# Moving the layer-norm apply and the expert residual accumulation from the Vector engine to GpSimd and ScalarE

A Trainium2 kernel in raw Bass, reviewed for correctness before it was run.

## The reference

~~~python
import numpy as np
import jax
import jax.numpy as jnp
def _softmax(x, axis=-1):
    return jax.nn.softmax(x, axis=axis)
def _gelu(x):
    return jax.nn.gelu(x, approximate=True)
def _silu(x):
    return jax.nn.silu(x)
def _sigmoid(x):
    return jax.nn.sigmoid(x)
def _layernorm(x, axis=-1, eps=1e-05):
    m = jnp.mean(x, axis=axis, keepdims=True)
    v = jnp.var(x, axis=axis, keepdims=True)
    return (x - m) / jnp.sqrt(v + eps)
def _scatter_add(tgt, idx, src, axis=0):
    return tgt.at[idx].add(src)
def _segment_sum(src, seg, n):
    return jax.ops.segment_sum(src, seg, n)
kernel_name = 'mk_xattn_ffn_d2_seqx_r8_38605a'
def setup_inputs(seed: int=0):
    np.random.seed(seed)
    _w = jnp.asarray
    def _rec_inputs():
        import jax
        import jax.numpy as jnp
        _rk = jax.random.key(seed)
        x = -0.000125 + 0.9999 * jax.random.normal(jax.random.fold_in(_rk, 1), (4, 256, 256), jnp.float32)
        _lenS = 256 - jax.random.randint(jax.random.fold_in(_rk, 7), (4,), 0, max(1, 256 // 4) + 1, jnp.int32)
        _lenS2 = 1601 - jax.random.randint(jax.random.fold_in(_rk, 8), (4,), 0, max(1, 1601 // 4) + 1, jnp.int32)
        _ctx_2048P = jax.random.normal(jax.random.fold_in(_rk, 11), (4, 16, 256), jnp.float32)
        _ctx_2048c = jax.random.dirichlet(jax.random.fold_in(_rk, 511), 0.3 * jnp.ones((16,), jnp.float32), (4, 1601))
        _ctx_2048t = jnp.einsum('bsk,bkd->bsd', _ctx_2048c, _ctx_2048P)
        _ctx_2048t = _ctx_2048t * jax.lax.rsqrt(jnp.mean(jnp.square(_ctx_2048t)) + 1e-12) * 0.953939
        ctx_2048 = -0.000514642 + 1.00011 * (_ctx_2048t + 0.3 * jax.random.normal(jax.random.fold_in(_rk, 611), (4, 1601, 256), jnp.float32))
        _validS = jnp.arange(256)[None, :] < _lenS[:, None]
        _validS2 = jnp.arange(1601)[None, :] < _lenS2[:, None]
        _causal = jnp.tril(jnp.ones((256, 256), dtype=bool))
        mask_BxS2_bk0 = jnp.logical_not(jnp.broadcast_to(_validS2[:, :], (4, 1601)))
        return (x, ctx_2048, mask_BxS2_bk0)
    x, ctx_2048, mask_BxS2_bk0 = _rec_inputs()
    def _L0_xattn_setup():
        import jax, jax.numpy as jnp
        import numpy as np
        key = jax.random.key(seed)
        k1, k2, k3 = jax.random.split(key, 3)
        B, S, D, M = (8, 256, 256, 128)
        hidden_states = jax.random.normal(k1, (B, S, D), dtype=jnp.float32)
        memory_tokens = jax.random.normal(k2, (B, M, D), dtype=jnp.float32)
        memory_mask = jax.random.randint(k3, (B, M), 0, 2).astype(jnp.bool_)
        return {'hidden_states': hidden_states, 'memory_tokens': memory_tokens, 'memory_mask': memory_mask}
    _L0_xattn_all = _L0_xattn_setup()
    _L0_xattn_in = {k: v for k, v in _L0_xattn_all.items() if k in ()}
    del _L0_xattn_all
    def _L0_ffn_setup():
        import jax, jax.numpy as jnp
        import numpy as np
        B, T, D = (4, 256, 256)
        E = 8
        K = 2
        F = 1024 // (E // 2)
        key = jax.random.key(seed)
        ks = jax.random.split(key, 5)
        s_in = 1.0 / np.sqrt(D)
        s_mid = 1.0 / np.sqrt(F)
        x = jax.random.normal(ks[0], (B, T, D), dtype=jnp.float32)
        Wr = jax.random.normal(ks[1], (D, E), dtype=jnp.float32) * s_in
        Wg = jax.random.normal(ks[2], (E, D, F), dtype=jnp.float32) * s_in
        Wu = jax.random.normal(ks[3], (E, D, F), dtype=jnp.float32) * s_in
        Wd = jax.random.normal(ks[4], (E, F, D), dtype=jnp.float32) * s_mid
        return {'x': x, 'Wr': Wr, 'Wg': Wg, 'Wu': Wu, 'Wd': Wd}
    _L0_ffn_all = _L0_ffn_setup()
    _L0_ffn_in = {k: v for k, v in _L0_ffn_all.items() if k in ('Wr', 'Wg', 'Wu', 'Wd')}
    del _L0_ffn_all
    def _L1_xattn_setup():
        import jax, jax.numpy as jnp
        import numpy as np
        key = jax.random.key(seed)
        k = jax.random.split(key, 6)
        B, S, D, NKV = (4, 512, 256, 64)
        inv = D ** (-0.5)
        return {'x': jax.random.normal(k[0], (B, S, D), jnp.float32), 'W_qkv': jax.random.normal(k[1], (3 * D, D), jnp.float32) * inv, 'W_o': jax.random.normal(k[2], (D, D), jnp.float32) * inv, 'beta_q': jnp.array(1.0, jnp.float32), 'beta_k': jnp.array(1.0, jnp.float32), 'gate': jnp.array(0.0, jnp.float32), 'log_tau': jnp.array(0.0, jnp.float32), 'K_mem': jax.random.normal(k[3], (B, NKV, D), jnp.float32), 'V_mem': jax.random.normal(k[4], (B, NKV, D), jnp.float32), 'clip_k': 54}
    _L1_xattn_all = _L1_xattn_setup()
    _L1_xattn_in = {k: v for k, v in _L1_xattn_all.items() if k in ('W_qkv', 'W_o', 'beta_q', 'beta_k', 'gate', 'log_tau')}
    del _L1_xattn_all
    def _L1_ffn_setup():
        import jax, jax.numpy as jnp
        import numpy as np
        EPS = 1e-05
        def activation_quant(x):
            scale = 127.0 / jnp.clip(jnp.max(jnp.abs(x), axis=-1, keepdims=True), EPS, None)
            return jnp.clip(jnp.round(x * scale), -128.0, 127.0) / scale
        def weight_quant(w):
            scale = 1.0 / jnp.clip(jnp.mean(jnp.abs(w)), EPS, None)
            return jnp.clip(jnp.round(w * scale), -1.0, 1.0) / scale
        def bitlinear(x, w):
            xq = x + jax.lax.stop_gradient(activation_quant(x) - x)
            wq = w + jax.lax.stop_gradient(weight_quant(w) - w)
            return jnp.einsum('bsd,hd->bsh', xq, wq)
        key = jax.random.key(seed)
        k1, k2, k3 = jax.random.split(key, 3)
        B, S, D, H = (4, 256, 256, 1024)
        x = jax.random.normal(k1, (B, S, D), dtype=jnp.float32)
        w1 = jax.random.normal(k2, (H, D), dtype=jnp.float32) * 0.02
        w2 = jax.random.normal(k3, (D, H), dtype=jnp.float32) * 0.02
        return {'x': x, 'w1': w1, 'w2': w2}
    _L1_ffn_all = _L1_ffn_setup()
    _L1_ffn_in = {k: v for k, v in _L1_ffn_all.items() if k in ('w1', 'w2')}
    del _L1_ffn_all
    return {'x': x, 'ctx_2048': ctx_2048, 'mask_BxS2_bk0': mask_BxS2_bk0, 'L0_ffn_Wr': _L0_ffn_in['Wr'], 'L0_ffn_Wg': _L0_ffn_in['Wg'], 'L0_ffn_Wu': _L0_ffn_in['Wu'], 'L0_ffn_Wd': _L0_ffn_in['Wd'], 'L1_xattn_W_qkv': _L1_xattn_in['W_qkv'], 'L1_xattn_W_o': _L1_xattn_in['W_o'], 'L1_xattn_beta_q': _L1_xattn_in['beta_q'], 'L1_xattn_beta_k': _L1_xattn_in['beta_k'], 'L1_xattn_gate': _L1_xattn_in['gate'], 'L1_xattn_log_tau': _L1_xattn_in['log_tau'], 'L1_ffn_w1': _L1_ffn_in['w1'], 'L1_ffn_w2': _L1_ffn_in['w2']}
def reference(x, ctx_2048, mask_BxS2_bk0, L0_ffn_Wr, L0_ffn_Wg, L0_ffn_Wu, L0_ffn_Wd, L1_xattn_W_qkv, L1_xattn_W_o, L1_xattn_beta_q, L1_xattn_beta_k, L1_xattn_gate, L1_xattn_log_tau, L1_ffn_w1, L1_ffn_w2):
    import jax
    import jax.numpy as jnp
    def _L0_xattn_ref(hidden_states, memory_tokens, memory_mask):
        import jax, jax.numpy as jnp
        import numpy as np
        B, S, D = hidden_states.shape
        scale = 1.0 / jnp.sqrt(jnp.asarray(D, hidden_states.dtype))
        scores = jnp.einsum('bsd,bmd->bsm', hidden_states, memory_tokens) * scale
        neg_inf = jnp.asarray(-1e+30, scores.dtype)
        scores = jnp.where(memory_mask[:, None, :], scores, neg_inf)
        attn = jax.nn.softmax(scores, axis=-1)
        readout = jnp.einsum('bsm,bmd->bsd', attn, memory_tokens)
        valid_b = jnp.any(memory_mask, axis=-1)
        out = jnp.where(valid_b[:, None, None], readout, jnp.zeros_like(readout))
        return out
    def _L0_ffn_ref(x, Wr, Wg, Wu, Wd):
        import jax, jax.numpy as jnp
        import numpy as np
        B, T, D = (4, 256, 256)
        E = 8
        K = 2
        F = 1024 // (E // 2)
        probs = jax.nn.softmax(x @ Wr, axis=-1)
        topk_w, topk_idx = jax.lax.top_k(probs, K)
        topk_w = topk_w / jnp.sum(topk_w, axis=-1, keepdims=True)
        output = jnp.zeros_like(x)
        for i in range(E):
            sel = topk_idx == i
            w_i = jnp.sum(topk_w * sel.astype(x.dtype), axis=-1, keepdims=True)
            h = jax.nn.silu(x @ Wg[i]) * (x @ Wu[i])
            e_out = h @ Wd[i]
            output = output + w_i * e_out
        return output
    def _L1_xattn_ref(x, W_qkv, W_o, beta_q, beta_k, gate, log_tau, K_mem, V_mem, clip_k):
        import jax, jax.numpy as jnp
        import numpy as np
        D = x.shape[-1]
        scale = D ** (-0.5)
        qkv = x @ W_qkv.T
        Q = qkv[..., :D]
        alpha = jax.nn.sigmoid(gate)
        tau = jnp.exp(log_tau)
        coef = (alpha * beta_q + (1.0 - alpha) * beta_k) * scale * tau
        scores = coef * jnp.einsum('bsd,bnd->bsn', Q, K_mem)
        scores = scores - jnp.max(scores, axis=-1, keepdims=True)
        thr = jax.lax.top_k(scores, clip_k)[0][..., -1:]
        scores = jnp.where(scores < thr, -jnp.inf, scores)
        att = jax.nn.softmax(scores, axis=-1)
        out = jnp.einsum('bsn,bnd->bsd', att, V_mem)
        return out @ W_o.T
    def _L1_ffn_ref(x, w1, w2):
        import jax, jax.numpy as jnp
        import numpy as np
        EPS = 1e-05
        def activation_quant(x):
            scale = 127.0 / jnp.clip(jnp.max(jnp.abs(x), axis=-1, keepdims=True), EPS, None)
            return jnp.clip(jnp.round(x * scale), -128.0, 127.0) / scale
        def weight_quant(w):
            scale = 1.0 / jnp.clip(jnp.mean(jnp.abs(w)), EPS, None)
            return jnp.clip(jnp.round(w * scale), -1.0, 1.0) / scale
        def bitlinear(x, w):
            xq = x + jax.lax.stop_gradient(activation_quant(x) - x)
            wq = w + jax.lax.stop_gradient(weight_quant(w) - w)
            return jnp.einsum('bsd,hd->bsh', xq, wq)
        h = bitlinear(x, w1)
        h = jax.nn.gelu(h, approximate=False)
        return bitlinear(h, w2)
    x = x + _L0_xattn_ref(_layernorm(x, axis=-1), ctx_2048, mask_BxS2_bk0)
    x = x + _L0_ffn_ref(_layernorm(x, axis=-1), L0_ffn_Wr, L0_ffn_Wg, L0_ffn_Wu, L0_ffn_Wd)
    x = x + _L1_xattn_ref(_layernorm(x, axis=-1), L1_xattn_W_qkv, L1_xattn_W_o, L1_xattn_beta_q, L1_xattn_beta_k, L1_xattn_gate, L1_xattn_log_tau, ctx_2048, ctx_2048, 54)
    x = x + _L1_ffn_ref(_layernorm(x, axis=-1), L1_ffn_w1, L1_ffn_w2)
    return x
_drawn_inputs = setup_inputs
def setup_inputs(seed=0):
    import zlib
    import numpy as np
    out = dict(_drawn_inputs(seed))
    spreads = {}
    factors = {}
    for name, (base, spread) in spreads.items():
        noise = np.random.default_rng([zlib.crc32(name.encode()), seed]).standard_normal(out[name].shape)
        drawn = base * np.exp(spread * noise) if base else spread * noise
        out[name] = jnp.asarray(drawn.astype(out[name].dtype))
    for name, factor in factors.items():
        out[name] = (out[name] * factor).astype(out[name].dtype)
    return out
~~~

## The kernel before

This version passed the check below.

Parts that the change does not touch are left out, as marked.

~~~python
from contextlib import ExitStack
import numpy as np
import concourse.bass as bass
from concourse import mybir
F32 = mybir.dt.float32
F32R = mybir.dt.float32r
BF16 = mybir.dt.bfloat16
U8 = mybir.dt.uint8
U32 = mybir.dt.uint32
ALU = mybir.AluOpType
ACT = mybir.ActivationFunctionType
AX = mybir.AxisListType
P = 128
B, S, D = 4, 256, 256
M = 1601
E = 8
F = 256
H4 = 1024
TOPK = 54
KC = D // P
NT = B * S // P
TB = S // P
EPS = 1e-5
SCALE = float(D) ** -0.5
NEG = -1.6e31
BELOW_ALL = -3.0e38
MAGIC = 12582912.0
KCHUNKS = [(0, 402), (402, 400), (802, 400), (1202, 399)]
NKC = len(KCHUNKS)
NMC = -(-M // P)
MROWS = [min(P, M - P * m) for m in range(NMC)]
UNITS = [[m for m in range(4 * u, 4 * u + 4) if m < NMC] for u in range(-(-NMC // 4))]
NU = len(UNITS)
HALF = -(-M // 2)
ROUNDS_H = -(-TOPK // 8)
ROUNDS_L = -(-(TOPK // 2) // 8)
RW = 2 * HALF
NK, NV, NGS, NG, NWD = 5, 5, 2, 3, 3
NHID, NPT = 3, 3
LA = 2
# ... lines 41 to 49 left out
def build():
# ... lines 51 to 59 left out
    def finish(t):
        while ("cut", t) not in s:
            fill(1)
    def norm(l, b):
        return [("stats", l, b), ("rstd", l, b), ("norm", l, b)]
    def columns(l, b):
# ... lines 66 to 104 left out
    def ffn(t):
        return [[("st4", t), ("rs4", t)], [("xq", t)], [("q4", t), ("q4e", t)],
                [("up", t, 0), ("gelu", t, 0), ("up", t, 1), ("gelu", t, 1)], [("gq", t)],
                [("h4T", t), ("h4e", t)], [("dn", t), ("fin", t)], [("store", t)]]
    def experts(b, tiles, extra, fills):
        chains = [(ffn(t), i) for i, t in enumerate(tiles)]
        s.extend([("router", b), ("rt1", b)])
        for e in range(E):
            s.extend([("G", b, e), ("silu", b, e), ("U", b, e), ("mul", b, e)])
            split(E * b + e + LA)
            if e:
                for i in range(TB):
                    s.extend([("down", b, e - 1, i), ("upd", b, e - 1, i)])
            else:
                s.extend([("egap", b), ("rt2", b)])
            for chain, late in chains:
                if 0 <= e - late < E - 1:
                    s.extend(chain[e - late])
            s.extend(extra.get(e, []))
            fill(fills)
        for i in range(TB):
            s.extend([("down", b, E - 1, i), ("upd", b, E - 1, i)])
        for chain, late in chains:
            for group in chain[E - late:] if late else chain[E - 1:]:
                s.extend(group)
    s.extend([("mask", 0)] + norm(1, 0) + columns(1, 0) + norm(1, 1))
    for n in range(LA):
        split(n)
    s.extend([("mask", 1)])
    scores1(0, 0, columns(1, 1))
    s.append(("wrs",))
    values(1, (0, 1), 0, [("r1", 0)])
    s.extend(norm(2, 0))
    scores1(1, 0, columns(2, 0))
    s.extend([("mask", 2), ("coef_e",), ("coef",), ("wload", 1)])
    experts(0, (), {1: [("wqa", 1)], 2: [("wqs", 1), ("wqb", 1)], 3: [("wload", 2)], 5: [("wqa", 2)],
                    6: [("wqs", 2), ("wqb", 2)]}, 0)
    s.extend(norm(3, 0) + norm(1, 2))
    values(1, (2, 3), 1, [("r1", 1)])
    s.extend(columns(3, 0))
# ... lines 145 to 192 left out
STEPS = build()
AT = {step: i for i, step in enumerate(STEPS)}
assert len(AT) == len(STEPS)
def count(*ops):
    return {step: n + 1 for n, step in enumerate(step for step in STEPS if step[0] in ops)}
COUNT = {op: count(op) for op in {step[0] for step in STEPS}}
def n(op, *key):
    return COUNT[op][(op, *key)]
T_USE = {step: i for i, step in enumerate(step for step in STEPS if step[0] in ("xT", "pT", "q4", "h4T"))}
S_USE = {step: i for i, step in enumerate(step for step in STEPS if step[0] in ("s1", "s3", "up"))}
O_USE = {}
for _step in STEPS:
    if _step[0] in ("router", "wqs", "down", "qT", "wo", "dn"):
        O_USE[_step] = len(O_USE)
    elif _step[0] == "pvm" and _step[3] == 0:
        for _o in ([0] if _step[1] == 1 else range(KC)):
            O_USE[("acc", _step[1], _step[2], _o)] = len(O_USE)
T_BY, S_BY, O_BY = list(T_USE), list(S_USE), list(O_USE)
PT_USE = {step[1:]: i for i, step in enumerate(step for step in STEPS if step[0] == "pT")}
PT_BY = list(PT_USE)
XN_BY = [step[1:] for step in STEPS if step[0] == "norm"]
XN_USE = {k: i for i, k in enumerate(XN_BY)}
XT_BY = [step[1:] for step in STEPS if step[0] == "xT" and step[1] != 2]
XT_USE = {k: i for i, k in enumerate(XT_BY)}
K_BY = [(int(step[0][1]), step[1] // 2, step[2]) for step in STEPS if step[0] in ("s1", "s3") and step[1] % 2 == 0]
V_BY = [((1, step[2] // 2, step[3]) if step[1] == 1 else (3, step[2], step[3])) for step in STEPS
        if step[0] == "pvm" and (step[1] == 3 or step[2] % 2 == 0)]
G_BY = [(b, e) for b in range(B) for e in range(E)]
K_USE = {k: i for i, k in enumerate(K_BY)}
V_USE = {k: i for i, k in enumerate(V_BY)}
def last_use_k(l, b, c):
    return ("s%d" % l, 2 * b + 1, c)
def last_use_v(l, a, g):
    return ("pvm", l, 2 * a + 1 if l == 1 else a, g)
def build_loads():
    loads = []
    for i, k in enumerate(K_BY):
        free = AT[last_use_k(*K_BY[i - NK])] if i >= NK else -1
        loads.append((free, AT[("s%d" % k[0], 2 * k[1], k[2])], ("k", *k)))
    for i, k in enumerate(V_BY):
        free = AT[last_use_v(*V_BY[i - NV])] if i >= NV else -1
        loads.append((free, AT[("pvm", k[0], 2 * k[1] if k[0] == 1 else k[1], k[2])], ("v", *k)))
# ... lines 235 to 240 left out
LOADS = build_loads()
def two_layers(nc, x, ctx, ctxT, mask, Wr, Wg, Wu, Wd, WqT, WoT, beta_q, beta_k, gate, log_tau, w1T, w2T, out):
    es = ExitStack()
    with es:
        def sb(name, shape, dt=F32):
            return es.enter_context(nc.sbuf_tensor(name, shape, dt))
        def sem(name):
            return es.enter_context(nc.semaphore(name))
# ... lines 249 to 256 left out
        fold = sb("fold", [P, 2, RW])
        x_res = sb("x_res", [P, NT, D])
        xn = sb("xn", [P, 2, TB, D])
        xT = sb("xT", [P, 2, KC, S])
        xT_hi = sb("xT_hi", [P, KC, S], F32R)
        xT_lo = sb("xT_lo", [P, KC, S], F32R)
        pT = sb("pT", [P, NPT, 4, P])
        qT = sb("qT", [P, KC, S])
        aT = sb("aT", [P, KC, P])
        hid = sb("hid", [P, NHID, 2, S])
        wq_sb = sb("wq_sb", [P, KC, D])
        wo_sb = sb("wo_sb", [P, KC, D])
        wr_raw = sb("wr_raw", [P, KC, E])
        wr_hi = sb("wr_hi", [P, KC, E], F32R)
        wr_lo = sb("wr_lo", [P, KC, E], F32R)
        w1q = sb("w1q", [P, KC, H4], BF16)
        w2q = sb("w2q", [P, H4 // P, D], BF16)
        mask_u8 = sb("mask_u8", [P, M], U8)
        mask_add = sb("mask_add", [P, 2, RW], BF16)
        xn4 = sb("xn4", [P, 2, D])
        xq = sb("xq", [P, 2, D], BF16)
        xqT = sb("xqT", [P, 2, KC, P], BF16)
        gel = sb("gel", [P, 2, H4])
        gel_q = sb("gel_q", [P, 2, H4], BF16)
        gelT = sb("gelT", [P, 2, H4], BF16)
        fin = sb("fin", [P, 2, D])
        ident = sb("ident", [P, P])
        ident_b = sb("ident_b", [P, P], BF16)
        ones = sb("ones", [P, P])
        iota8 = sb("iota8", [P, E])
        minus_half = sb("minus_half", [P, TB])
        bn = sb("bn", [P, 2, TB, 6])
        mv = sb("mv", [P, 2, TB, 2])
        var_eps = sb("var_eps", [P, 2, TB])
        rstd = sb("rstd", [P, 2, TB])
        bn4 = sb("bn4", [P, 2, 6])
        mv4 = sb("mv4", [P, 2, 2])
        var4 = sb("var4", [P, NT])
        rstd4 = sb("rstd4", [P, NT])
# ... lines 296 to 328 left out
        def bank(name):
            return es.enter_context(nc.psum_tensor(name, [P, 512], F32))
# ... lines 331 to 333 left out
        G_bank, U_bank = bank("G"), bank("U")
        x_in = [sem(f"x_in{b}") for b in range(B)]
        k_in = [sem(f"k_in{i}") for i in range(NK)]
        v_in = [sem(f"v_in{i}") for i in range(NV)]
        gu_in = [sem(f"gu_in{i}") for i in range(NGS)]
        wd_in = [sem(f"wd_in{i}") for i in range(NWD)]
        fixed_in, wr_in, small_in, mask_in, w_in = (sem(k) for k in ("fixed_in", "wr_in", "small_in", "mask_in", "w_in"))
        stored = [sem("stored0"), sem("stored1")]
        consts, pool_link = sem("consts"), sem("pool_link")
        lo_done, rstd_done, rs4_done = (sem(k) for k in ("lo_done", "rstd_done", "rs4_done"))
        hi_done, mask_done, xTe_done, pTe_done, exp1_done = (
            sem(k) for k in ("hi_done", "mask_done", "xTe_done", "pTe_done", "exp1_done"))
        silu_done, egap_done, coef_e_done, qTe_done, s3e_done = (
            sem(k) for k in ("silu_done", "egap_done", "coef_e_done", "qTe_done", "s3e_done"))
        exp3_done, aTe_done, gelu_done = (sem(k) for k in ("exp3_done", "aTe_done", "gelu_done"))
        xT_done, s1_done, pT_done, pvm_done, router_done = (
            sem(k) for k in ("xT_done", "s1_done", "pT_done", "pvm_done", "router_done"))
        G_done, U_done, down_done, wqs_done, qT_done = (
            sem(k) for k in ("G_done", "U_done", "down_done", "wqs_done", "qT_done"))
        s3_done, wo_done, q4_done, up_done, h4T_done, dn_done = (
            sem(k) for k in ("s3_done", "wo_done", "q4_done", "up_done", "h4T_done", "dn_done"))
        dve_link = sem("dve_link")
        stats_done, norm_done, xTlo_done, s1e_done, max1_done, r1_done, x1_done = (
            sem(k) for k in ("stats_done", "norm_done", "xTlo_done", "s1e_done", "max1_done", "r1_done", "x1_done"))
        rt1_done, rt2_done, rout_taken, mul_done, upd_done, coef_done = (
            sem(k) for k in ("rt1_done", "rt2_done", "rout_taken", "mul_done", "upd_done", "coef_done"))
        wrs_done, wqa_done, wqb_done, wsum_taken, thr_done, cut_done, topmax_done = (
            sem(k) for k in ("wrs_done", "wqa_done", "wqb_done", "wsum_taken", "thr_done", "cut_done", "topmax_done"))
        x3_done, st4_done, xq_done, q4e_done, gq_done, h4e_done, fin_done = (
            sem(k) for k in ("x3_done", "st4_done", "xq_done", "q4e_done", "gq_done", "h4e_done", "fin_done"))
        block = es.enter_context(nc.Block())
        mask = mask.bitcast(U8).rearrange("(b m) -> b m", b=B)
        def t_bank(step):
            return T_bank[T_USE[step] % 2]
        def s_bank(step):
            return S_bank[S_USE[step] % 2]
        def o_bank(step):
            return O_bank[O_USE[step] % 2]
        def acc(l, t, o=0):
# ... lines 373 to 377 left out
        def last_x_update(eng, l, b, t):
# ... lines 379 to 382 left out
            elif l == 3:
                eng.wait_ge(upd_done, n("upd", b, E - 1, t % TB))
        @block.sync
        def _(sp):
            x_v = x.rearrange("(t p) d -> p t d", p=P)
            sp.dma_start(x_res[:, 0:2, :], x_v[:, 0:2, :]).then_inc(x_in[0], 16)
            for kind, *key in LOADS:
                if kind == "x":
                    b = key[0]
                    sp.dma_start(x_res[:, 2 * b:2 * b + 2, :], x_v[:, 2 * b:2 * b + 2, :]).then_inc(x_in[b], 16)
                elif kind == "k":
                    l, b, c = key
# ... lines 395 to 420 left out
                else:
                    b, e = key
                    i = E * b + e
                    if i >= NWD:
                        sp.wait_ge(down_done, n("down", *G_BY[i - NWD], TB - 1))
                    sp.dma_start(wd_ring[:, i % NWD, :, :], Wd[e].rearrange("(k p) d -> p k d", p=P)) \
                      .then_inc(wd_in[i % NWD], 16)
        @block.gpsimd
        def _(pool):
            pool.memset(ident[:, :], 0.0).then_inc(pool_link, 1)
            pool.memset(ones[:, :], 1.0).then_inc(consts, 1)
            pool.memset(minus_half[:, :], -0.5).then_inc(consts, 1)
            pool.wait_ge(pool_link, 1)
            pool.affine_select(out=ident[:, :], in_=ident[:, :], compare_op=ALU.not_equal, fill=1.0, base=0,
                               pattern=[[-1, P]], channel_multiplier=1).then_inc(consts, 1)
            pool.memset(ident_b[:, :], 0.0).then_inc(pool_link, 1)
            pool.wait_ge(pool_link, 2)
            pool.affine_select(out=ident_b[:, :], in_=ident_b[:, :], compare_op=ALU.not_equal, fill=1.0, base=0,
                               pattern=[[-1, P]], channel_multiplier=1).then_inc(consts, 1)
            for e in range(E):
                pool.memset(iota8[:, e:e + 1], float(e)).then_inc(consts, 1)
            pool.memset(cand_l[:, :, 0:1], -BELOW_ALL).then_inc(consts, 1)
            pool.memset(row3[:, :, M:RW], BELOW_ALL).then_inc(consts, 1)
            pool.wait_ge(consts, 6 + E)
            for step in STEPS:
                op, key = step[0], step[1:]
                if op == "rstd":
                    i = XN_USE[key] % 2
                    pool.wait_ge(stats_done, n("stats", *key))
                    pool.tensor_tensor(rstd[:, i, :], var_eps[:, i, :], minus_half[:, :], ALU.pow) \
                        .then_inc(rstd_done, 1)
                elif op == "rs4":
                    pool.wait_ge(st4_done, n("st4", *key))
                    t = key[0]
                    pool.tensor_tensor(rstd4[:, t:t + 1], var4[:, t:t + 1], minus_half[:, 0:1], ALU.pow).then_inc(rs4_done, 1)
                elif op == "lo":
                    b, e = key
                    i = E * b + e
                    pool.wait_ge(hi_done, n("hi", b, e))
                    pool.tensor_tensor(gu_lo[:, i % NG, :, :], gu_stage[:, i % NGS, :, :],
                                       gu_hi[:, i % NG, :, :].bitcast(F32), ALU.subtract).then_inc(lo_done, 1)
        @block.scalar
        def _(act):
# ... lines 464 to 466 left out
            act.dma_start(wo_sb[:, :, :], WoT.rearrange("(k p) d -> p k d", p=P)).then_inc(fixed_in, 16)
            for i, v in enumerate((beta_q, beta_k, gate, log_tau)):
                act.dma_start(scal[:, i:i + 1], v.partition_broadcast(P)).then_inc(small_in, 16)
            for step in STEPS:
# ... lines 471 to 481 left out
                elif op == "xTe":
                    l, b = key
                    act.wait_ge(xT_done, n("xT", l, b))
                    src = t_bank(("xT", l, b))[:, :]
                    if l == 2:
# ... lines 487 to 489 left out
                    else:
# ... lines 491 to 497 left out
                        dst = xT[:, i % 2, :, :]
                    act.activation(dst.rearrange("p k s -> p (k s)"), src, ACT.Copy).then_inc(xTe_done, 1)
                elif op == "exp1":
                    t = key[0]
# ... lines 502 to 505 left out
                elif op == "pTe":
# ... lines 507 to 512 left out
                    act.activation(pT[0:r, i % NPT, :, :].rearrange("p a s -> p (a s)")[:, 0:w],
                                   t_bank(("pT", *key))[0:r, 0:w], ACT.Copy).then_inc(pTe_done, 1)
                elif op == "hi":
                    b, e = key
                    i = E * b + e
                    act.wait_ge(gu_in[i % NGS], 32 * (i // NGS + 1))
                    if i >= NG:
                        act.wait_ge(U_done, n("U", *G_BY[i - NG]))
                    act.activation(gu_hi[:, i % NG, :, :], gu_stage[:, i % NGS, :, :], ACT.Copy).then_inc(hi_done, 1)
                elif op == "silu":
                    b, e = key
                    i = E * b + e
                    act.wait_ge(G_done, n("G", b, e))
                    if i >= NHID:
                        act.wait_ge(down_done, n("down", *G_BY[i - NHID], TB - 1))
                    act.activation(hid[:, i % NHID, :, :].rearrange("p f s -> p (f s)"), G_bank[:, :], ACT.Silu) \
                       .then_inc(silu_done, 1)
                elif op == "egap":
                    act.wait_ge(rt1_done, n("rt1", *key))
                    act.activation(egap[:, :], gap[:, :], ACT.Exp).then_inc(egap_done, 1)
                elif op == "coef_e":
                    act.wait_ge(small_in, 64)
                    act.activation(scal[:, 4:5], scal[:, 2:3], ACT.Exp, scale=-1.0).then_inc(coef_e_done, 1)
                    act.activation(scal[:, 5:6], scal[:, 3:4], ACT.Exp).then_inc(coef_e_done, 1)
                elif op == "wload":
                    which = key[0]
                    if which == 2:
# ... lines 540 to 547 left out
                elif op == "qTe":
# ... lines 549 to 553 left out
                    act.activation(qT[:, :, :].rearrange("p k s -> p (k s)"), o_bank(("qT", b))[:, :], ACT.Copy,
                                   scale=scal[:, 11:12]).then_inc(qTe_done, 1)
                elif op == "s3e":
                    t, c = key
# ... lines 558 to 571 left out
                elif op == "aTe":
                    t, o = key
                    act.wait_ge(pvm_done, n("pvm", 3, t, NU - 1))
                    if t:
                        act.wait_ge(wo_done, n("wo", t - 1))
                    act.activation(aT[:, o, :], acc(3, t, o)[:, 0:P], ACT.Copy).then_inc(aTe_done, 1)
                elif op == "gelu":
                    t, h = key
# ... lines 580 to 582 left out
                    act.activation(gel[:, t % 2, 512 * h:512 * h + 512], s_bank(("up", t, h))[:, :], ACT.Gelu,
                                   scale=xdeq[:, t:t + 1]).then_inc(gelu_done, 1)
                elif op == "store":
                    t = key[0]
# ... lines 587 to 591 left out
        def _(pe):
            def product(dst, a, b, first, last):
                pe.matmul(dst, a[0], b[0], start=first, stop=False)
                pe.matmul(dst, a[0], b[1], start=False, stop=False)
# ... lines 596 to 622 left out
            def o_free(step):
# ... lines 624 to 627 left out
                if op == "acc" and key[0] == 1:
                    pe.wait_ge(x1_done, n("x1", key[1]))
                elif op == "acc":
                    pe.wait_ge(aTe_done, n("aTe", key[1], key[2]))
                elif op == "router":
                    pe.wait_ge(rout_taken, n("rt1", *key))
                elif op == "wqs":
                    pe.wait_ge(wsum_taken, n("wqs", *key))
                elif op == "down":
                    pe.wait_ge(upd_done, n("upd", *key))
                elif op == "qT":
                    pe.wait_ge(qTe_done, n("qTe", *key))
                elif op == "wo":
                    pe.wait_ge(x3_done, n("x3", *key))
                else:
                    pe.wait_ge(fin_done, n("fin", *key))
            pe.wait_ge(consts, 6 + E)
            for step in STEPS:
                op, key = step[0], step[1:]
                if op == "xT":
                    l, b = key
                    t_free(step)
                    pe.wait_ge(norm_done, n("norm", l, b))
                    for k in range(KC):
                        for i in range(TB):
                            mm = pe.transpose(t_bank(step)[:, (TB * k + i) * P:(TB * k + i + 1) * P],
                                              xn[:, XN_USE[key] % 2, i, k * P:(k + 1) * P], ident[:, :])
                    mm.then_inc(xT_done, 1)
                elif op in ("s1", "s3"):
                    t, c = key
# ... lines 658 to 735 left out
                elif op == "down":
# ... lines 737 to 741 left out
                    for f in range(F // P):
                        mm = pe.matmul(o_bank(step)[:, 0:D], hid[:, j % NHID, f, i * P:(i + 1) * P],
                                       wd_ring[:, j % NWD, f, :], start=f == 0, stop=f == F // P - 1)
                    mm.then_inc(down_done, 1)
                elif op == "wqs":
                    o_free(step)
# ... lines 748 to 767 left out
                elif op == "q4":
                    t = key[0]
                    t_free(step)
                    pe.wait_ge(xq_done, n("xq", t))
                    tb = t_bank(step)[:, :].bitcast(BF16)
                    for k in range(KC):
# ... lines 774 to 801 left out
        def _(dve):
# ... lines 803 to 808 left out
            for step in STEPS:
                op, key = step[0], step[1:]
                if op == "stats":
                    l, b = key
                    i = XN_USE[key] % 2
                    for j in range(TB):
                        last_x_update(dve, l, b, 2 * b + j)
                        last = dve.bn_stats(bn[:, i, j, :], x_res[:, 2 * b + j, :])
                    link(last)
                    for j in range(TB):
                        last = dve.bn_aggr(mv[:, i, j, :], bn[:, i, j, :])
                    link(last)
                    dve.tensor_scalar(var_eps[:, i, :], mv[:, i, :, 1], EPS, None, ALU.add).then_inc(stats_done, 1)
                elif op == "norm":
                    l, b = key
                    i = XN_USE[key]
                    dve.wait_ge(rstd_done, n("rstd", l, b))
                    if i >= 2:
                        dve.wait_ge(xT_done, n("xT", *XN_BY[i - 2]))
                    for j in range(TB):
                        last = dve.tensor_scalar(xn[:, i % 2, j, :], x_res[:, 2 * b + j, :], mv[:, i % 2, j, 0:1],
                                                 rstd[:, i % 2, j:j + 1], ALU.subtract, ALU.mult)
                    last.then_inc(norm_done, 1)
                elif op == "xTlo":
                    b = key[0]
                    dve.wait_ge(xTe_done, n("xTe", 2, b))
                    dve.tensor_tensor(xT_lo[:, :, :].rearrange("p k s -> p (k s)"), t_bank(("xT", 2, b))[:, :],
                                      xT_hi[:, :, :].rearrange("p k s -> p (k s)").bitcast(F32), ALU.subtract) \
                       .then_inc(xTlo_done, 1)
                elif op == "s1e":
                    t, c = key
                    c0, w = KCHUNKS[c]
# ... lines 841 to 845 left out
                    dve.tensor_tensor_reduce(out=row1[:, t % 2, c0:c0 + w], in0=s_bank(("s1", t, c))[:, 0:w],
                                             in1=mask_add[:, (t // 2) % 2, c0:c0 + w], scale=1.0, scalar=BELOW_ALL,
                                             op0=ALU.add, op1=ALU.max, accum_out=mx1c[:, t % 2, c:c + 1]) \
                       .then_inc(s1e_done, 1)
                elif op == "max1":
# ... lines 851 to 855 left out
                elif op == "r1":
# ... lines 857 to 859 left out
                    dve.scalar_tensor_tensor(out=r1[:, t:t + 2], in0=mx1[:, t:t + 2], scalar=NEG / 16,
                                             in1=r1[:, t:t + 2], op0=ALU.is_gt, op1=ALU.mult).then_inc(r1_done, 1)
                elif op == "x1":
                    t = key[0]
# ... lines 864 to 866 left out
                    dve.scalar_tensor_tensor(out=x_res[:, t, :], in0=acc(1, t)[:, 0:D], scalar=r1[:, t:t + 1],
                                             in1=x_res[:, t, :], op0=ALU.mult, op1=ALU.add).then_inc(x1_done, 1)
                elif op == "wrs":
                    dve.wait_ge(wr_in, 16)
# ... lines 871 to 874 left out
                elif op == "rt1":
                    b = key[0]
                    dve.wait_ge(router_done, n("router", b))
                    dve.tensor_copy(logits[:, :, :].rearrange("p t e -> p (t e)"),
                                    o_bank(("router", b))[:, 0:TB * E]).then_inc(rout_taken, 1)
                    dve.wait_ge(rout_taken, n("rt1", b))
                    for i in range(TB):
                        last = dve.max(top8[:, i, :], logits[:, i, :])
                    link(last)
                    dve.tensor_tensor(gap[:, :], top8[:, :, 1], top8[:, :, 0], ALU.subtract).then_inc(rt1_done, 1)
                    for i in range(TB):
                        last = dve.max_index(idx8[:, i, :], top8[:, i, :], logits[:, i, :])
                    link(last)
                    link(dve.tensor_copy(idxf[:, :, :], idx8[:, :, :]))
                elif op == "rt2":
                    b = key[0]
                    dve.wait_ge(egap_done, n("egap", b))
                    link(dve.tensor_scalar(w_top[:, 1, :], egap[:, :], 1.0, None, ALU.add))
                    link(dve.reciprocal(w_top[:, 0, :], w_top[:, 1, :]))
                    link(dve.tensor_tensor(w_top[:, 1, :], egap[:, :], w_top[:, 0, :], ALU.mult))
                    if b:
                        dve.wait_ge(upd_done, n("upd", b - 1, E - 1, TB - 1))
                    for i in range(TB):
                        dve.tensor_scalar(w_tmp[:, i, :], iota8[:, :], idxf[:, i, 0:1], w_top[:, 0, i:i + 1],
                                          ALU.is_equal, ALU.mult)
                        last = dve.tensor_scalar(w_sel[:, i, :], iota8[:, :], idxf[:, i, 1:2], w_top[:, 1, i:i + 1],
                                                 ALU.is_equal, ALU.mult)
                    link(last)
                    dve.tensor_tensor(w_sel[:, :, :], w_sel[:, :, :], w_tmp[:, :, :], ALU.add).then_inc(rt2_done, 1)
                elif op == "mul":
                    b, e = key
                    i = E * b + e
                    dve.wait_ge(silu_done, n("silu", b, e))
                    dve.wait_ge(U_done, n("U", b, e))
                    h = hid[:, i % NHID, :, :].rearrange("p f s -> p (f s)")
                    dve.tensor_tensor(h, h, U_bank[:, :], ALU.mult).then_inc(mul_done, 1)
                elif op == "upd":
                    b, e, i = key
                    t = 2 * b + i
                    dve.wait_ge(down_done, n("down", b, e, i))
                    if e:
                        dve.wait_ge(upd_done, n("upd", b, e - 1, i))
                    else:
                        dve.wait_ge(rt2_done, n("rt2", b))
                    dve.scalar_tensor_tensor(out=x_res[:, t, :], in0=o_bank(("down", b, e, i))[:, 0:D],
                                             scalar=w_sel[:, i, e:e + 1], in1=x_res[:, t, :],
                                             op0=ALU.mult, op1=ALU.add).then_inc(upd_done, 1)
                elif op == "coef":
                    dve.wait_ge(coef_e_done, 2)
                    col = lambda c: scal[:, c:c + 1]
                    link(dve.tensor_scalar(col(6), col(4), 1.0, None, ALU.add))
                    link(dve.reciprocal(col(7), col(6)))
                    link(dve.tensor_scalar(col(8), col(7), -1.0, 1.0, ALU.mult, ALU.add))
                    link(dve.tensor_tensor(col(8), col(8), col(1), ALU.mult))
                    link(dve.scalar_tensor_tensor(out=col(9), in0=col(0), scalar=col(7), in1=col(8),
                                                  op0=ALU.mult, op1=ALU.add))
                    link(dve.tensor_scalar(col(10), col(9), SCALE, None, ALU.mult))
                    dve.tensor_tensor(col(11), col(10), col(5), ALU.mult).then_inc(coef_done, 1)
                elif op == "wqa":
                    which = key[0]
# ... lines 935 to 937 left out
                    dve.wait_ge(w_in, 16 if which == 1 else 48)
                    dve.tensor_reduce(wabs[:, i:i + 1], w_raw, AX.XY, ALU.add, apply_absolute_value=True) \
                       .then_inc(wqa_done, 1)
                elif op == "wqb":
# ... lines 942 to 944 left out
                    dve.tensor_scalar(wdeq[:, i:i + 1], o_bank(("wqs", which))[:, i:i + 1], 1.0 / (D * H4), EPS,
                                      ALU.mult, ALU.max).then_inc(wsum_taken, 1)
                    dve.wait_ge(wsum_taken, which)
                    link(dve.reciprocal(wscl[:, i:i + 1], wdeq[:, i:i + 1]))
                    link(dve.tensor_scalar(w_raw, w_raw, wscl[:, i:i + 1], MAGIC, ALU.mult, ALU.add))
                    link(dve.tensor_scalar(w_raw, w_raw, MAGIC, 1.0, ALU.subtract, ALU.min))
                    dve.tensor_scalar(w_ints[which], w_raw, -1.0, None, ALU.max).then_inc(wqb_done, 1)
                elif op == "pairs":
                    t = key[0]
# ... lines 954 to 978 left out
                elif op == "thr":
                    t = key[0]
                    half = TOPK // 2
                    link(dve.tensor_tensor(split_min[:, :], cand_h[:, t % 2, TOPK - 1 - half:TOPK],
                                           cand_l[:, t % 2, half::-1], ALU.min))
                    dve.tensor_reduce(thr3[:, t:t + 1], split_min[:, :], AX.X, ALU.max).then_inc(thr_done, 1)
                elif op == "cut":
                    t = key[0]
# ... lines 987 to 992 left out
                elif op == "x3":
                    t = key[0]
                    dve.wait_ge(wo_done, n("wo", t))
                    dve.wait_ge(cut_done, n("cut", t))
                    dve.wait_ge(upd_done, n("upd", t // 2, E - 1, t % 2))
                    dve.scalar_tensor_tensor(out=x_res[:, t, :], in0=o_bank(("wo", t))[:, 0:D], scalar=r3[:, t:t + 1],
                                             in1=x_res[:, t, :], op0=ALU.mult, op1=ALU.add).then_inc(x3_done, 1)
                elif op == "st4":
                    t = key[0]
                    dve.wait_ge(x3_done, n("x3", t))
                    link(dve.bn_stats(bn4[:, t % 2, :], x_res[:, t, :]))
                    link(dve.bn_aggr(mv4[:, t % 2, :], bn4[:, t % 2, :]))
                    dve.tensor_scalar(var4[:, t:t + 1], mv4[:, t % 2, 1:2], EPS, None, ALU.add).then_inc(st4_done, 1)
                elif op == "xq":
                    t = key[0]
                    c = slice(t, t + 1)
                    dve.wait_ge(rs4_done, n("rs4", t))
                    link(dve.tensor_scalar(xn4[:, t % 2, :], x_res[:, t, :], mv4[:, t % 2, 0:1], rstd4[:, t:t + 1], ALU.subtract, ALU.mult))
                    link(dve.tensor_reduce(xmx[:, c], xn4[:, t % 2, :], AX.X, ALU.max, apply_absolute_value=True))
                    link(dve.tensor_scalar(xmx[:, c], xmx[:, c], EPS, None, ALU.max))
                    link(dve.reciprocal(xinv[:, c], xmx[:, c]))
                    link(dve.tensor_scalar(xscl[:, c], xinv[:, c], 127.0, None, ALU.mult))
                    dve.tensor_scalar(xdeq[:, c], xmx[:, c], wdeq[:, 0:1], 1.0 / 127.0, ALU.mult, ALU.mult)
                    link(dve.tensor_scalar(xn4[:, t % 2, :], xn4[:, t % 2, :], xscl[:, c], MAGIC, ALU.mult, ALU.add))
                    if t >= 2:
                        dve.wait_ge(q4_done, n("q4", t - 2))
                    dve.tensor_scalar(xq[:, t % 2, :], xn4[:, t % 2, :], MAGIC, -128.0, ALU.subtract, ALU.max).then_inc(xq_done, 1)
                elif op == "q4e":
                    t = key[0]
                    dve.wait_ge(q4_done, n("q4", t))
                    if t >= 2:
                        dve.wait_ge(up_done, n("up", t - 2, 1))
                    dve.tensor_scalar(xqT[:, t % 2, :, :].rearrange("p k s -> p (k s)"),
                                      t_bank(("q4", t))[:, :].bitcast(BF16)[:, 0:D], 127.0, None, ALU.min) \
                       .then_inc(q4e_done, 1)
                elif op == "gq":
                    t = key[0]
                    c = slice(t, t + 1)
                    dve.wait_ge(gelu_done, n("gelu", t, 1))
                    link(dve.tensor_reduce(gmx[:, c], gel[:, t % 2, :], AX.X, ALU.max, apply_absolute_value=True))
                    link(dve.tensor_scalar(gmx[:, c], gmx[:, c], EPS, None, ALU.max))
                    link(dve.reciprocal(ginv[:, c], gmx[:, c]))
                    link(dve.tensor_scalar(gscl[:, c], ginv[:, c], 127.0, None, ALU.mult))
                    dve.tensor_scalar(gdeq[:, c], gmx[:, c], wdeq[:, 1:2], 1.0 / 127.0, ALU.mult, ALU.mult)
                    link(dve.tensor_scalar(gel[:, t % 2, :], gel[:, t % 2, :], gscl[:, c], MAGIC, ALU.mult, ALU.add))
                    if t >= 2:
                        dve.wait_ge(h4T_done, n("h4T", t - 2))
# ... lines 1040 to 1048 left out
                elif op == "fin":
# ... lines 1050 to 1053 left out
                    dve.scalar_tensor_tensor(out=fin[:, t % 2, :], in0=o_bank(("dn", t))[:, 0:D], scalar=gdeq[:, t:t + 1],
                                             in1=x_res[:, t, :], op0=ALU.mult, op1=ALU.add).then_inc(fin_done, 1)
def kernel(**inputs):
    import concourse.bacc as bacc
# ... lines 1058 to 1072 left out
    args = [nc.dram_tensor(k, v.shape, mybir.dt.from_np(v.dtype), kind="ExternalInput").ap()
            for k, v in arrays.items()]
    out = nc.dram_tensor("out", (B * S, D), F32, kind="ExternalOutput").ap()
# ... lines 1076 to 1079 left out
~~~

## The change

The change takes load off the Vector engine. The normalisation step `norm` now runs on GpSimd beside `rstd`. Each expert update is split in two: ScalarE scales the `down` PSUM result by its router weight into a two-slot `share` buffer, and GpSimd adds that into `x_res`. The `down` bank is released as soon as ScalarE has read it, and `xn4` shrinks to one slot to make room in SBUF.

~~~diff
--- before.py
+++ after.py
@@ -113,18 +113,18 @@
             s.extend([("G", b, e), ("silu", b, e), ("U", b, e), ("mul", b, e)])
             split(E * b + e + LA)
             if e:
                 for i in range(TB):
-                    s.extend([("down", b, e - 1, i), ("upd", b, e - 1, i)])
+                    s.extend([("down", b, e - 1, i), ("sc", b, e - 1, i), ("upd", b, e - 1, i)])
             else:
                 s.extend([("egap", b), ("rt2", b)])
             for chain, late in chains:
                 if 0 <= e - late < E - 1:
                     s.extend(chain[e - late])
             s.extend(extra.get(e, []))
             fill(fills)
         for i in range(TB):
-            s.extend([("down", b, E - 1, i), ("upd", b, E - 1, i)])
+            s.extend([("down", b, E - 1, i), ("sc", b, E - 1, i), ("upd", b, E - 1, i)])
         for chain, late in chains:
             for group in chain[E - late:] if late else chain[E - 1:]:
                 s.extend(group)
     s.extend([("mask", 0)] + norm(1, 0) + columns(1, 0) + norm(1, 1))
@@ -211,8 +211,10 @@
 PT_USE = {step[1:]: i for i, step in enumerate(step for step in STEPS if step[0] == "pT")}
 PT_BY = list(PT_USE)
 XN_BY = [step[1:] for step in STEPS if step[0] == "norm"]
 XN_USE = {k: i for i, k in enumerate(XN_BY)}
+SC_BY = [step[1:] for step in STEPS if step[0] == "sc"]
+SC_USE = {k: i for i, k in enumerate(SC_BY)}
 XT_BY = [step[1:] for step in STEPS if step[0] == "xT" and step[1] != 2]
 XT_USE = {k: i for i, k in enumerate(XT_BY)}
 K_BY = [(int(step[0][1]), step[1] // 2, step[2]) for step in STEPS if step[0] in ("s1", "s3") and step[1] % 2 == 0]
 V_BY = [((1, step[2] // 2, step[3]) if step[1] == 1 else (3, step[2], step[3])) for step in STEPS
@@ -263,8 +265,9 @@
         pT = sb("pT", [P, NPT, 4, P])
         qT = sb("qT", [P, KC, S])
         aT = sb("aT", [P, KC, P])
         hid = sb("hid", [P, NHID, 2, S])
+        share = sb("share", [P, 2, D])
         wq_sb = sb("wq_sb", [P, KC, D])
         wo_sb = sb("wo_sb", [P, KC, D])
         wr_raw = sb("wr_raw", [P, KC, E])
         wr_hi = sb("wr_hi", [P, KC, E], F32R)
@@ -272,9 +275,9 @@
         w1q = sb("w1q", [P, KC, H4], BF16)
         w2q = sb("w2q", [P, H4 // P, D], BF16)
         mask_u8 = sb("mask_u8", [P, M], U8)
         mask_add = sb("mask_add", [P, 2, RW], BF16)
-        xn4 = sb("xn4", [P, 2, D])
+        xn4 = sb("xn4", [P, D])
         xq = sb("xq", [P, 2, D], BF16)
         xqT = sb("xqT", [P, 2, KC, P], BF16)
         gel = sb("gel", [P, 2, H4])
         gel_q = sb("gel_q", [P, 2, H4], BF16)
@@ -344,8 +347,9 @@
         hi_done, mask_done, xTe_done, pTe_done, exp1_done = (
             sem(k) for k in ("hi_done", "mask_done", "xTe_done", "pTe_done", "exp1_done"))
         silu_done, egap_done, coef_e_done, qTe_done, s3e_done = (
             sem(k) for k in ("silu_done", "egap_done", "coef_e_done", "qTe_done", "s3e_done"))
+        sc_done = sem("sc_done")
         exp3_done, aTe_done, gelu_done = (sem(k) for k in ("exp3_done", "aTe_done", "gelu_done"))
         xT_done, s1_done, pT_done, pvm_done, router_done = (
             sem(k) for k in ("xT_done", "s1_done", "pT_done", "pvm_done", "router_done"))
         G_done, U_done, down_done, wqs_done, qT_done = (
@@ -448,8 +452,26 @@
                     i = XN_USE[key] % 2
                     pool.wait_ge(stats_done, n("stats", *key))
                     pool.tensor_tensor(rstd[:, i, :], var_eps[:, i, :], minus_half[:, :], ALU.pow) \
                         .then_inc(rstd_done, 1)
+                elif op == "norm":
+                    l, b = key
+                    i = XN_USE[key]
+                    pool.wait_ge(rstd_done, n("rstd", l, b))
+                    if i >= 2:
+                        pool.wait_ge(xT_done, n("xT", *XN_BY[i - 2]))
+                    for j in range(TB):
+                        last = pool.tensor_scalar(xn[:, i % 2, j, :], x_res[:, 2 * b + j, :], mv[:, i % 2, j, 0:1],
+                                                  rstd[:, i % 2, j:j + 1], ALU.subtract, ALU.mult)
+                    last.then_inc(norm_done, 1)
+                elif op == "upd":
+                    b, e, i = key
+                    t = 2 * b + i
+                    pool.wait_ge(sc_done, n("sc", b, e, i))
+                    if e:
+                        pool.wait_ge(upd_done, n("upd", b, e - 1, i))
+                    pool.tensor_tensor(x_res[:, t, :], x_res[:, t, :], share[:, SC_USE[key] % 2, :], ALU.add) \
+                        .then_inc(upd_done, 1)
                 elif op == "rs4":
                     pool.wait_ge(st4_done, n("st4", *key))
                     t = key[0]
                     pool.tensor_tensor(rstd4[:, t:t + 1], var4[:, t:t + 1], minus_half[:, 0:1], ALU.pow).then_inc(rs4_done, 1)
@@ -526,8 +548,17 @@
                     if i >= NHID:
                         act.wait_ge(down_done, n("down", *G_BY[i - NHID], TB - 1))
                     act.activation(hid[:, i % NHID, :, :].rearrange("p f s -> p (f s)"), G_bank[:, :], ACT.Silu) \
                        .then_inc(silu_done, 1)
+                elif op == "sc":
+                    b, e, i = key
+                    act.wait_ge(down_done, n("down", b, e, i))
+                    if e == 0:
+                        act.wait_ge(rt2_done, n("rt2", b))
+                    if SC_USE[key] >= 2:
+                        act.wait_ge(upd_done, n("upd", *SC_BY[SC_USE[key] - 2]))
+                    act.activation(share[:, SC_USE[key] % 2, :], o_bank(("down", b, e, i))[:, 0:D], ACT.Copy,
+                                   scale=w_sel[:, i, e:e + 1]).then_inc(sc_done, 1)
                 elif op == "egap":
                     act.wait_ge(rt1_done, n("rt1", *key))
                     act.activation(egap[:, :], gap[:, :], ACT.Exp).then_inc(egap_done, 1)
                 elif op == "coef_e":
@@ -633,9 +664,9 @@
                     pe.wait_ge(rout_taken, n("rt1", *key))
                 elif op == "wqs":
                     pe.wait_ge(wsum_taken, n("wqs", *key))
                 elif op == "down":
-                    pe.wait_ge(upd_done, n("upd", *key))
+                    pe.wait_ge(sc_done, n("sc", *key))
                 elif op == "qT":
                     pe.wait_ge(qTe_done, n("qTe", *key))
                 elif op == "wo":
                     pe.wait_ge(x3_done, n("x3", *key))
@@ -818,18 +849,8 @@
                     for j in range(TB):
                         last = dve.bn_aggr(mv[:, i, j, :], bn[:, i, j, :])
                     link(last)
                     dve.tensor_scalar(var_eps[:, i, :], mv[:, i, :, 1], EPS, None, ALU.add).then_inc(stats_done, 1)
-                elif op == "norm":
-                    l, b = key
-                    i = XN_USE[key]
-                    dve.wait_ge(rstd_done, n("rstd", l, b))
-                    if i >= 2:
-                        dve.wait_ge(xT_done, n("xT", *XN_BY[i - 2]))
-                    for j in range(TB):
-                        last = dve.tensor_scalar(xn[:, i % 2, j, :], x_res[:, 2 * b + j, :], mv[:, i % 2, j, 0:1],
-                                                 rstd[:, i % 2, j:j + 1], ALU.subtract, ALU.mult)
-                    last.then_inc(norm_done, 1)
                 elif op == "xTlo":
                     b = key[0]
                     dve.wait_ge(xTe_done, n("xTe", 2, b))
                     dve.tensor_tensor(xT_lo[:, :, :].rearrange("p k s -> p (k s)"), t_bank(("xT", 2, b))[:, :],
@@ -892,9 +913,9 @@
                     link(dve.tensor_scalar(w_top[:, 1, :], egap[:, :], 1.0, None, ALU.add))
                     link(dve.reciprocal(w_top[:, 0, :], w_top[:, 1, :]))
                     link(dve.tensor_tensor(w_top[:, 1, :], egap[:, :], w_top[:, 0, :], ALU.mult))
                     if b:
-                        dve.wait_ge(upd_done, n("upd", b - 1, E - 1, TB - 1))
+                        dve.wait_ge(sc_done, n("sc", b - 1, E - 1, TB - 1))
                     for i in range(TB):
                         dve.tensor_scalar(w_tmp[:, i, :], iota8[:, :], idxf[:, i, 0:1], w_top[:, 0, i:i + 1],
                                           ALU.is_equal, ALU.mult)
                         last = dve.tensor_scalar(w_sel[:, i, :], iota8[:, :], idxf[:, i, 1:2], w_top[:, 1, i:i + 1],
@@ -907,19 +928,8 @@
                     dve.wait_ge(silu_done, n("silu", b, e))
                     dve.wait_ge(U_done, n("U", b, e))
                     h = hid[:, i % NHID, :, :].rearrange("p f s -> p (f s)")
                     dve.tensor_tensor(h, h, U_bank[:, :], ALU.mult).then_inc(mul_done, 1)
-                elif op == "upd":
-                    b, e, i = key
-                    t = 2 * b + i
-                    dve.wait_ge(down_done, n("down", b, e, i))
-                    if e:
-                        dve.wait_ge(upd_done, n("upd", b, e - 1, i))
-                    else:
-                        dve.wait_ge(rt2_done, n("rt2", b))
-                    dve.scalar_tensor_tensor(out=x_res[:, t, :], in0=o_bank(("down", b, e, i))[:, 0:D],
-                                             scalar=w_sel[:, i, e:e + 1], in1=x_res[:, t, :],
-                                             op0=ALU.mult, op1=ALU.add).then_inc(upd_done, 1)
                 elif op == "coef":
                     dve.wait_ge(coef_e_done, 2)
                     col = lambda c: scal[:, c:c + 1]
                     link(dve.tensor_scalar(col(6), col(4), 1.0, None, ALU.add))
@@ -1006,18 +1016,18 @@
                 elif op == "xq":
                     t = key[0]
                     c = slice(t, t + 1)
                     dve.wait_ge(rs4_done, n("rs4", t))
-                    link(dve.tensor_scalar(xn4[:, t % 2, :], x_res[:, t, :], mv4[:, t % 2, 0:1], rstd4[:, t:t + 1], ALU.subtract, ALU.mult))
-                    link(dve.tensor_reduce(xmx[:, c], xn4[:, t % 2, :], AX.X, ALU.max, apply_absolute_value=True))
+                    link(dve.tensor_scalar(xn4[:, :], x_res[:, t, :], mv4[:, t % 2, 0:1], rstd4[:, t:t + 1], ALU.subtract, ALU.mult))
+                    link(dve.tensor_reduce(xmx[:, c], xn4[:, :], AX.X, ALU.max, apply_absolute_value=True))
                     link(dve.tensor_scalar(xmx[:, c], xmx[:, c], EPS, None, ALU.max))
                     link(dve.reciprocal(xinv[:, c], xmx[:, c]))
                     link(dve.tensor_scalar(xscl[:, c], xinv[:, c], 127.0, None, ALU.mult))
                     dve.tensor_scalar(xdeq[:, c], xmx[:, c], wdeq[:, 0:1], 1.0 / 127.0, ALU.mult, ALU.mult)
-                    link(dve.tensor_scalar(xn4[:, t % 2, :], xn4[:, t % 2, :], xscl[:, c], MAGIC, ALU.mult, ALU.add))
+                    link(dve.tensor_scalar(xn4[:, :], xn4[:, :], xscl[:, c], MAGIC, ALU.mult, ALU.add))
                     if t >= 2:
                         dve.wait_ge(q4_done, n("q4", t - 2))
-                    dve.tensor_scalar(xq[:, t % 2, :], xn4[:, t % 2, :], MAGIC, -128.0, ALU.subtract, ALU.max).then_inc(xq_done, 1)
+                    dve.tensor_scalar(xq[:, t % 2, :], xn4[:, :], MAGIC, -128.0, ALU.subtract, ALU.max).then_inc(xq_done, 1)
                 elif op == "q4e":
                     t = key[0]
                     dve.wait_ge(q4_done, n("q4", t))
                     if t >= 2:
~~~

## The check

The check is the build for the chip, then a run in the instruction-level simulator with its race detector on. The run must end, and the outputs must be finite and agree with the reference within bounds. The ways it can end:

A. it passes
B. a data race: two accesses to the same memory (SBUF, PSUM or DRAM) that nothing orders, a PSUM bank conflict among them
C. a semaphore race: a wait that different increments can meet, or an increment or clear that is not ordered with a wait and can change what the wait sees
D. deadlock or hang: instructions wait on each other for ever, whether the build finds the cycle, the simulator stops, or the run times out
E. NaN or inf turns up in an output or on the way
F. wrong values: finite, but they differ from the reference by more than the check allows
G. a read of memory that was never written or still holds another tile's data, or an access out of bounds
H. the build refuses the kernel: no space, an operand or instruction that the hardware rules do not allow, or a check of the builder such as low-precision accumulation
I. the chip stops the program with an error

## The review, before the run

**`share`.** ScalarE writes slot `SC_USE[key] % 2` and GpSimd reads it after `pool.wait_ge(sc_done, n("sc", b, e, i))`. Reuse is guarded by `act.wait_ge(upd_done, n("upd", *SC_BY[SC_USE[key] - 2]))`. `sc` and `upd` are appended as adjacent pairs, so the k-th of one matches the k-th of the other. Safe.

**`down` banks.** ScalarE is now the only reader, and `o_free` waits on `sc_done` for that key. Safe.

**`w_sel` / `w_tmp`.** `rt2` waits for the last `sc` of the previous batch before rewriting. ScalarE runs in order, so all earlier reads are done. That `sc` chain started from `rt2_done`, so the old `w_tmp` read is also behind it.

**`x_res`.**
- `upd` at e=0 is reached through norm, xT, router, rt1, egap, rt2 and sc, so it follows the GpSimd read in `norm(2, b)`.
- Later experts wait on `upd_done` of e-1.
- `stats` at l=3 and `x3` wait on the last `upd`.
- `x1` and `x3` overwrite only after score chains that need the matching `xT`. Safe.

**`xn`.** GpSimd keeps the `xT_done` wait for use i-2, and PE waits on `norm_done`. Only the second of the two `tensor_scalar` calls increments. That relies on in-order completion within the engine, as the Vector version did.

**`rstd`.** It is both written and read on GpSimd, with `pool.wait_ge(rstd_done, ...)` for the read after write. Safe.

**`xn4`.** One slot, touched only by the Vector engine. Inside `experts` the staggered chains put `q4e(t)`, which waits on `q4_done`, before `xq(t+1)`. The in-place rewrite stays linked.

**Waits and deadlock.** Every new wait names an earlier entry of `STEPS`, and each compute engine walks `STEPS` in order. No cycle appears. `sc_done` and `upd_done` each have one incrementing engine.

**Build and numerics.** `ACT.Copy` with a per-partition `scale` is already used by `qTe`. GpSimd touches SBUF only, as the Trainium skill's PSUM page requires. The product is rounded and then added in fp32, so the values should match. SBUF grows by 2 KiB for `share` less 1 KiB for `xn4`; the buffers are large, so a small risk remains.

**`mv` and `var_eps`: the weak place.** Both have two slots indexed by `XN_USE % 2`. The Vector engine writes them in `stats`; GpSimd now reads `var_eps` in `rstd` and `mv` in `norm`.

Before, the `link` wait after `bn_stats` in `stats(i+2)` put its later writes behind every reader, because the Vector engine ran `norm(i)` itself after waiting on `rstd_done`. That wait is gone. `stats` gained no wait on `norm_done` for `XN_BY[i - 2]`; it waits only through `last_x_update`. The guard `xT_done` for i-2 moved to GpSimd and protects `xn` only.

Order must therefore come indirectly. The uses run (1,0), (1,1), (2,0), (3,0), (1,2), then presumably (2,1), (3,1), (1,3), (2,2) and so on.

- Use 2 after use 0: `x1` of batch 0 depends on `xT(1,0)`. Ordered.
- Use 3 after use 1: `s1e` of batch 1 needs `xT(1,1)`. Ordered.
- Use 4 after use 2: `rt1(0)` depends on `xT(2,0)`. Ordered.
- Use 5, (2,1), after use 3, (3,0), both slot 1: `stats(2,1)` waits on `x1` of tiles 2 and 3. Their `pvm` steps come from `values(1, (2, 3), 1, ...)`, which precedes `columns(3, 0)` on PE. Nothing in that chain depends on GpSimd having run `norm(3,0)`.

Only a Vector step that waits on post-`xT(3,0)` work, such as `pairs` after `s3e`, would close the gap, if the unshown schedule puts one before `norm(2,1)`. The natural place for `norm(2,1)` is right after the columns, before any such step. Then `bn_aggr` into `mv[:, 1, ...]` is unordered with GpSimd's read of the same bytes. Use 8, (2,2), after use 6, (3,1), has the same shape.

This place deserves the least trust, and no line shown closes it.

Chances: A 0.33, B 0.50, C 0.02, D 0.03, E 0.01, F 0.03, G 0.01, H 0.06, I 0.01.

Forecast: B

## The result

The version failed with a data race.

~~~text
RaceCondition: Single-core race (core 0)
WRITE(mv) without proper synchronization with prior op READ(mv) which is Pool instruction #58, but this WRITE is only synchronized with Pool instructions through #56.
Prior Instruction I-472 :  PL TensorScalarPtr wait:S[xT_done]>=2 out=[dt.float32@xn_set+512:[[1024, 128], [1, 256]]] in=[dt.float32@x_res_set:[[2048, 128], [1, 256]], dt.float32@mv_set+4:[[8, 128], [1, 1]], dt.float32@rstd_set+2:[[4, 128], [1, 1]]] op0=AluOpType.subtract reverse0=False op1=AluOpType.mult reverse1=False apply_transpose=False is_tensor_scalar_addr=False is_scalar_tensor_tensor=False is_tensor_tensor_scan=False negate_second_output=False 
Current Instruction I-4615 : DVE BNStatsAggregate wait:S[dve_link]>=35 out=[dt.float32@mv_set+4:[[8, 128], [1, 2]]] in=[dt.float32@bn_set+12:[[24, 128], [1, 6]]] 
~~~

## The repair

A later version passed the same check. Against the failing version:

~~~diff
--- before.py
+++ after.py
@@ -836,18 +836,20 @@
                 links[0] += 1
                 ins.then_inc(dve_link, 1)
                 dve.wait_ge(dve_link, links[0])
             dve.wait_ge(consts, 6 + E)
             for step in STEPS:
                 op, key = step[0], step[1:]
                 if op == "stats":
                     l, b = key
                     i = XN_USE[key] % 2
+                    if XN_USE[key] >= 2:
+                        dve.wait_ge(norm_done, n("norm", *XN_BY[XN_USE[key] - 2]))
                     for j in range(TB):
                         last_x_update(dve, l, b, 2 * b + j)
                         last = dve.bn_stats(bn[:, i, j, :], x_res[:, 2 * b + j, :])
                     link(last)
                     for j in range(TB):
                         last = dve.bn_aggr(mv[:, i, j, :], bn[:, i, j, :])
                     link(last)
                     dve.tensor_scalar(var_eps[:, i, :], mv[:, i, :, 1], EPS, None, ALU.add).then_inc(stats_done, 1)
                 elif op == "xTlo":
~~~

## Why

**The fault.** `mv` has two slots, chosen by `XN_USE[key] % 2`. The Vector engine writes a slot in `stats`: `dve.bn_aggr(mv[:, i, j, :], bn[:, i, j, :])`. Before the change the Vector engine also read it, in `norm`. The `link` wait after `bn_stats` in `stats` of use i+2 therefore put `bn_aggr` behind `norm` of use i on that engine.

The change moved `norm` to GpSimd, where `pool.tensor_scalar(...)` takes `mv[:, i % 2, j, 0:1]` as its scalar. `stats` gained no wait in exchange. The `xT_done` wait that travelled with `norm` guards the `xn` slot, not `mv`.

**The reader.** The operands of I-472 identify it.
- `xn` has 1024 elements per partition, so `xn_set+512` is slot 1, j = 0. `mv_set+4` and `rstd_set+2` are also slot 1, j = 0.
- `x_res_set` carries no offset, so it is tile 0, batch 0.
- The printed part of `build()` gives uses (1,0), (1,1), (2,0), (3,0), (1,2) as 0 to 4. Only (3,0), use 3, is batch 0 in slot 1.
- Its guard is `n("xT", *XN_BY[1])`, the second `xT`. This matches `wait:S[xT_done]>=2`.

So the read is the first GpSimd instruction of `norm(3, 0)`.

**The writer.** I-4615 writes `mv_set+4`, two elements, from `bn_set+12`: again slot 1, j = 0. Element 4 is the overlap. The next `stats` in slot 1 is use 5, and the Vector engine reaches it before any later odd use. Its key lies in left-out lines; the review took it to be (2,1).

**No order between them.** The only cross-engine waits in `stats` are those of `last_x_update`. `stats(3, 0)` waits on the last expert's `upd_done`, which GpSimd raises before it starts `rstd(3, 0)` and `norm(3, 0)`. Nothing the Vector engine waits on after that reaches `norm(3, 0)` before the reported write. The tool says so: the write is synchronized "through #56" and the read is "#58".

**The repair.** It adds two lines in `stats`:

`if XN_USE[key] >= 2:`
`dve.wait_ge(norm_done, n("norm", *XN_BY[XN_USE[key] - 2]))`

For use 5 this waits until `norm_done` reaches 4, the count of use 3. That count is raised on the second `tensor_scalar` of `norm`, after both reads of the slot.

The wait also covers `var_eps`. GpSimd reads it in `rstd`, and `norm` waits on `rstd_done` before it runs. The wait names an earlier step of `STEPS`, and the later version passed, so it closed no cycle.

This is a cure: it supplies the missing write-after-read order for every reuse. The other lines of the hunk are context.

**Not settled.** The run stopped at the first race, so it does not show whether a later reuse, such as use 8 after use 6, was unordered too. The wait would cover those as well.

## On a chip

It could do harm: the Vector engine could put the next block's mean into `mv` while GpSimd still reads it, and `norm` would then normalise with the wrong mean and give finite wrong values. The Trainium skill's page "Trainium Architecture — The Big Picture" says the engines run in parallel, synchronise only through semaphores, and that unsynchronised access to one memory is a real hazard. Whether GpSimd would ever lag far enough here is shown by nothing above; the run shows only that no order exists.

## The review in hindsight

The forecast was right, in letter and in place. The deciding step was to stop at a buffer whose declaration and writer the diff leaves unchanged, and to ask what had ordered its reuse: "That wait is gone. `stats` gained no wait on `norm_done` for `XN_BY[i - 2]`".

It then went through the reuses one at a time. It closed 2 after 0, 3 after 1 and 4 after 2 through real dependency chains. It singled out use 5 after use 3 in slot 1, and the read in the tool's message is `norm(3, 0)`, use 3.

It also saw why the inherited `xT_done` wait does not help, since it "protects `xn` only". It said openly that an unshown schedule could have closed the gap, and it put B at 0.50. The key (2,1) for use 5 and the case of use 8 remain its presumption.

## What to carry to other kernels

When a step moves to another engine, list every buffer it reads as well as those it writes. For each one ask whether reuse was safe only because reader and next writer shared an engine, so that the engine's wait on its own later work, such as `link` here, covered the reader. A guard on the step's output slot that moves with the step does not protect its inputs; the producer of those inputs must be ordered after the consumer's completion, for example by its own wait, before it reuses a slot. Some reuses may be ordered through long dependency chains while one is not, so check each reuse in schedule order.
